# A change to a kernel

A Trainium2 kernel in raw Bass. Each change is traced through the code before it is run; then its result is given, and at the end why.

## The kernel

This version passes the check below.

~~~python
import concourse.bass as bass
from concourse import mybir
from contextlib import ExitStack
F32 = mybir.dt.float32
F32R = mybir.dt.float32r
BF16 = mybir.dt.bfloat16
I32 = mybir.dt.int32
ALU = mybir.AluOpType
ACT = mybir.ActivationFunctionType
AX = mybir.AxisListType
P = 128
LANES = 2
HALF_STEPS = 2
QUAD_STEPS = 2 * HALF_STEPS
COLS = HALF_STEPS * LANES * P
HOLD = 2.0 ** 100
def gru_kernel(nc, item_his, seq_lens, embedding, gate_kernel, gate_bias, cand_kernel, cand_bias, out):
    B, T = item_his.shape
    N_ITEMS, D = embedding.shape
    H = cand_bias.shape[0]
    GROUPS = B // P
    assert GROUPS == 4 and H == P and 2 * D == P
    STEPS = 2 * T + 4 * QUAD_STEPS
    MASK_BLOCKS = -(-STEPS // P)
    REC = T + 2
    MAX_TURN = T // QUAD_STEPS + 1
    MAX_QUADS = MAX_TURN + T // QUAD_STEPS
    TURN_BITS = MAX_TURN.bit_length()
    QUAD_SHIFT = QUAD_STEPS.bit_length() - 1
    COPY_BITS = 4
    EARLY = 3 * HALF_STEPS
    assert EARLY <= 2 * QUAD_STEPS
    TURN_BLOCKS = -(-(MAX_QUADS + 2) // P)
    sorted_dram = nc.dram_tensor("sorted_dram", [B, REC], I32, kind="Internal").ap()
    ended_dram = nc.dram_tensor("ended_dram", [MASK_BLOCKS * P, LANES * P], BF16, kind="Internal").ap()
    turn_dram = nc.dram_tensor("turn_dram", [TURN_BLOCKS * P, LANES * P], I32, kind="Internal").ap()
    ctx = ExitStack()
    with ctx:
        def sb(name, shape, dt):
            return ctx.enter_context(nc.sbuf_tensor(name, shape, dt))
        def pb(name):
            return ctx.enter_context(nc.psum_tensor(name, [P, COLS], F32))
        def sem(name):
            return ctx.enter_context(nc.semaphore(name))
        len_row_i = sb("len_row_i", [P, B], I32)
        key_row = sb("key_row", [P, B], F32)
        number_row = sb("number_row", [P, B], F32)
        records = sb("records", [P, GROUPS, REC], I32)
        wrap = sb("wrap", [P, GROUPS, T], F32)
        number_col = sb("number_col", [P, GROUPS], F32)
        key_col = sb("key_col", [P, GROUPS], F32)
        above = sb("above", [P, B], F32)
        rank_f = sb("rank_f", [P, GROUPS], F32)
        ranked = sb("ranked", [P, GROUPS, REC], I32)
        items = sb("items", [P, LANES, STEPS], I32)
        shifted = sb("shifted", [P, LANES, STEPS], I32)
        early_items = sb("early_items", [P, LANES, EARLY], I32)
        turns_first = sb("turns_first", [P, LANES], I32)
        turn_col = sb("turn_col", [P, LANES], I32)
        turn_col_1 = sb("turn_col_1", [P, LANES], I32)
        turn_col_f = sb("turn_col_f", [P, LANES], F32)
        turn_bits = sb("turn_bits", [P, TURN_BITS, LANES], I32)
        before_turn = sb("before_turn", [P, LANES, T], I32)
        upper = sb("upper", [P, GROUPS], F32)
        place_f = sb("place_f", [P, GROUPS], F32)
        place_i = sb("place_i", [P, GROUPS], I32)
        to_place = sb("to_place", [P, GROUPS, B], F32)
        len_wide = sb("len_wide", [P, GROUPS, P], F32)
        early_f = sb("early_f", [P, GROUPS, EARLY + 1], F32)
        early = sb("early", [P, GROUPS, EARLY + 1], I32)
        mirror = sb("mirror", [P, GROUPS], F32)
        len_f = sb("len_f", [P, GROUPS], F32)
        ones = sb("ones", [P, P], F32)
        zeros = sb("zeros", [P, P], F32)
        ident = sb("ident", [P, P], F32)
        len_row = sb("len_row", [P, GROUPS, P], F32)
        len_up = sb("len_up", [P, GROUPS, P], I32)
        quad_row = sb("quad_row", [P, GROUPS, P], I32)
        turn_step = sb("turn_step", [P, LANES, P], F32)
        column_quads = sb("column_quads", [P, LANES, P], F32)
        most = sb("most", [P, 1], F32)
        counts = sb("counts", [P, 1], I32)
        second_end = sb("second_end", [P, LANES, P], F32)
        step_col = sb("step_col", [P, MASK_BLOCKS], F32)
        first_over = [sb(f"first_over{i}", [P, LANES, P], F32) for i in range(2)]
        past_turn = [sb(f"past_turn{i}", [P, LANES, P], F32) for i in range(2)]
        second_on = [sb(f"second_on{i}", [P, LANES, P], F32) for i in range(2)]
        ended = sb("ended", [P, MASK_BLOCKS, LANES * P], BF16)
        turns = sb("turns", [P, TURN_BLOCKS, LANES * P], I32)
        w_x = sb("w_x", [P, 3 * H], F32)
        w_x_hi = sb("w_x_hi", [P, 3 * H], F32R)
        w_x_lo = sb("w_x_lo", [P, 3 * H], F32R)
        w_h = sb("w_h", [P, 3 * H], F32)
        bias_row = sb("bias_row", [1, 3 * H], F32)
        bias_rest = sb("bias_rest", [1, 2, 3 * H], F32)
        bias_part = sb("bias_part", [1, 4, 3 * H], BF16)
        bias_w = sb("bias_w", [4, 3 * H], BF16)
        turn_now = sb("turn_now", [P, LANES, P], I32)
        item_now = [sb(f"item_now{j}", [P, 4], I32) for j in range(2)]
        x_raw = [sb(f"x_raw{j}", [P, 4, D], F32) for j in range(2)]
        x_split = [sb(f"x_split{j}", [P, 4, 2, D], F32) for j in range(2)]
        x_parts = [sb(f"x_parts{j}", [P, COLS], F32R) for j in range(2)]
        aux = [sb(f"aux{j}", [4, COLS], BF16) for j in range(2)]
        h = [sb(f"h{l}", [P, P], F32) for l in range(LANES)]
        r_gate = [sb(f"r_gate{l}", [P, P], F32) for l in range(LANES)]
        u_gate = [sb(f"u_gate{l}", [P, P], F32) for l in range(LANES)]
        rh = [sb(f"rh{l}", [P, P], F32) for l in range(LANES)]
        fresh = [sb(f"fresh{l}", [P, P], F32) for l in range(LANES)]
        kept = [sb(f"kept{l}", [P, P], F32) for l in range(LANES)]
        cand = [sb(f"cand{l}", [P, P], F32) for l in range(LANES)]
        first_final = [sb(f"first_final{l}", [P, P], F32) for l in range(LANES)]
        final_rows = sb("final_rows", [P, GROUPS, H], F32)
        RC = [[pb(f"RC{l}{j}") for j in range(2)] for l in range(LANES)]
        U = [pb(f"U{l}") for l in range(LANES)]
        xT = [pb(f"xT{j}") for j in range(2)]
        s_in_len = sem("in_len")
        s_in_his = sem("in_his")
        s_in_w = sem("in_w")
        s_in_bias = sem("in_bias")
        s_bias_rows = sem("bias_rows")
        s_const = sem("const")
        s_pool = sem("pool_chain")
        s_dve = sem("dve_chain")
        s_w_hi = sem("w_x_hi_ready")
        s_w_lo = sem("w_x_lo_ready")
        s_bias = sem("bias_parts_ready")
        s_ends = sem("ends_ready")
        s_cleared = sem("first_final_cleared")
        s_ended_rest = sem("ended_rest_ready")
        s_rank = sem("rank_ready")
        s_scattered = sem("scattered")
        s_ranked = sem("ranked_landed")
        s_to_place = sem("to_place_ready")
        s_lens = sem("lens_spread")
        s_counts = sem("counts_ready")
        s_early = sem("early_items_ready")
        s_items = sem("items_ready")
        s_ended = sem("ended_ready")
        s_ended_out = sem("ended_stored")
        s_aux = sem("aux_ready")
        s_item_now = sem("item_now_ready")
        s_item_seen = sem("item_now_seen")
        s_x = [sem(f"x_landed{j}") for j in range(2)]
        s_end = [sem(f"ended_landed{j}") for j in range(2)]
        s_xT = sem("xT_ready")
        s_hi = sem("hi_ready")
        s_lo = sem("lo_ready")
        s_parts = sem("x_parts_ready")
        s_xu = sem("x_update_done")
        s_h = [sem(f"h_ready{l}") for l in range(LANES)]
        s_rpre = [sem(f"r_pre{l}") for l in range(LANES)]
        s_upre = [sem(f"u_pre{l}") for l in range(LANES)]
        s_cpre = [sem(f"c_pre{l}") for l in range(LANES)]
        s_r = [sem(f"r_gate{l}") for l in range(LANES)]
        s_u = [sem(f"u_gate{l}") for l in range(LANES)]
        s_c = [sem(f"c_ready{l}") for l in range(LANES)]
        s_rh = [sem(f"rh_ready{l}") for l in range(LANES)]
        s_kept = [sem(f"kept_ready{l}") for l in range(LANES)]
        s_fresh = [sem(f"fresh_ready{l}") for l in range(LANES)]
        s_zeroed = sem("turned_zeroed")
        s_turns = sem("turns_ready")
        s_turns_out = sem("turns_stored")
        s_turn = sem("turn_landed")
        s_turn_seen = sem("turn_seen")
        s_final = sem("final_transposed")
        s_rows = sem("final_rows_ready")
        s_act = sem("act_table")
        s_out = sem("out_stored")
        s_loads_over = sem("loads_over")
        block = ctx.enter_context(nc.Block())
        def pair(lane):
            return slice(lane * HALF_STEPS * P, (lane + 1) * HALF_STEPS * P)
        def r_col(step):
            return slice(step * P, (step + 1) * P)
        def c_col(step):
            return r_col(HALF_STEPS + step)
        def quads(eng):
            eng.wait_ge(s_counts, 1)
            return eng.value_load(counts[0:1, 0:1], min_val=1, max_val=MAX_QUADS)
        def ended_block(eng, i, link, blk):
            now = step_col[:, blk:blk + 1]
            firsts = slice(0, LANES)
            eng.tensor_scalar(first_over[i][:, :, :], len_row[:, firsts, :], now, None, ALU.is_le)
            link(eng.tensor_scalar(past_turn[i][:, :, :], turn_step[:, :, :], now, None, ALU.is_le))
            link(eng.tensor_tensor(second_on[i][:, :, :], past_turn[i][:, :, :], first_over[i][:, :, :], ALU.subtract))
            link(eng.tensor_scalar(past_turn[i][:, :, :], second_end[:, :, :], now, None, ALU.is_le))
            return eng.tensor_tensor(ended[:, blk, :].rearrange("p (l b) -> p l b", l=LANES),
                                     past_turn[i][:, :, :], second_on[i][:, :, :], ALU.subtract)
        @block.sync
        def _(sp):
            lens_1 = seq_lens.rearrange("(o b) -> o b", o=1)
            sp.dma_start(len_row_i[:, :], lens_1.to_broadcast([P, B])).then_inc(s_in_len, 16)
            sp.dma_start(records[:, :, T], seq_lens.rearrange("(p g) -> p g", g=GROUPS),
                         allow_slow_non_contiguous=True).then_inc(s_in_len, 16)
            sp.dma_start(records[:, :, 0:T], item_his.rearrange("(p g) t -> p g t", g=GROUPS)).then_inc(s_in_his, 16)
            for half in range(2):
                rows = slice(half * D, half * D + D)
                sp.dma_start(w_x[rows, 0:2 * H], gate_kernel[0:D, :]).then_inc(s_in_w, 16)
                sp.dma_start(w_x[rows, 2 * H:3 * H], cand_kernel[0:D, :]).then_inc(s_in_w, 16)
            sp.dma_start(w_h[:, 0:2 * H], gate_kernel[D:D + H, :]).then_inc(s_in_w, 16)
            sp.dma_start(w_h[:, 2 * H:3 * H], cand_kernel[D:D + H, :]).then_inc(s_in_w, 16)
            sp.dma_start(bias_row[:, 0:2 * H], gate_bias.rearrange("(o b) -> o b", o=1)).then_inc(s_in_bias, 16)
            sp.dma_start(bias_row[:, 2 * H:3 * H], cand_bias.rearrange("(o b) -> o b", o=1)).then_inc(s_in_bias, 16)
            sp.wait_ge(s_scattered, 16 * GROUPS)
            sp.dma_start(ranked[:, :, :], sorted_dram.rearrange("(g p) c -> p g c", p=P)).then_inc(s_ranked, 16)
            sp.wait_ge(s_bias, 1)
            for row in range(4):
                sp.dma_start(bias_w[row:row + 1, :], bias_part[0:1, row, :]).then_inc(s_bias_rows, 16)
            def store_ended(blk):
                sp.dma_start(ended_dram[blk * P:(blk + 1) * P, :], ended[:, blk, :]).then_inc(s_ended_out, 16)
            def store_turns(blk):
                sp.wait_ge(s_turns, blk + 1)
                sp.dma_start(turn_dram[blk * P:(blk + 1) * P, :], turns[:, blk, :]).then_inc(s_turns_out, 16)
            def load_turn(quad):
                row = turn_dram[bass.ds(quad, 1), :]
                sp.dma_start(turn_now[:, :, :].rearrange("p l b -> p (l b)"),
                             row.to_broadcast([P, LANES * P])).then_inc(s_turn, 16)
            def load_ended(j, first_step):
                rows = ended_dram[bass.ds(first_step, HALF_STEPS), :].rearrange("s (l b) -> l s b", l=LANES)
                sp.dma_start(aux[j][3:4, :].rearrange("o (l s b) -> o l s b", l=LANES, b=P),
                             rows.unsqueeze(0)).then_inc(s_end[j], 16)
            sp.wait_ge(s_ended, 1)
            store_ended(0)
            store_turns(0)
            sp.wait_ge(s_aux, 1)
            sp.wait_ge(s_ended_out, 16)
            load_ended(0, 0)
            load_ended(1, HALF_STEPS)
            sp.wait_ge(s_turns_out, 16)
            load_turn(1)
            for blk in range(1, TURN_BLOCKS):
                store_turns(blk)
            for blk in range(1, MASK_BLOCKS):
                sp.wait_ge(s_ended_rest, blk)
                store_ended(blk)
            n = quads(sp)
            sp.wait_ge(s_ended_out, 16 * MASK_BLOCKS)
            sp.wait_ge(s_turns_out, 16 * TURN_BLOCKS)
            with sp.Fori(0, n) as q:
                for j in range(2):
                    sp.wait_ge(s_xu, 2 * q + j + 1)
                    load_ended(j, q * QUAD_STEPS + QUAD_STEPS + j * HALF_STEPS)
                sp.wait_ge(s_zeroed, q + 1)
                load_turn(q + 2)
            sp.wait_ge(s_end[0], 16 * n + 16)
            sp.wait_ge(s_end[1], 16 * n + 16)
            sp.wait_ge(s_turn, 16 * n + 16)
            sp.sem_inc(s_loads_over, 1)
        @block.gpsimd
        def _(pool):
            nc.gpsimd.iota(number_row[:, :], pattern=[[1, B]], base=0, channel_multiplier=0,
                           allow_small_or_imprecise_dtypes=True).then_inc(s_const, 1)
            nc.gpsimd.iota(number_col[:, :], pattern=[[1, GROUPS]], base=0, channel_multiplier=GROUPS,
                           allow_small_or_imprecise_dtypes=True).then_inc(s_const, 1)
            nc.gpsimd.iota(records[:, :, T + 1], pattern=[[1, GROUPS]], base=0,
                           channel_multiplier=GROUPS).then_inc(s_const, 1)
            chain = [0]
            def link(ins):
                chain[0] += 1
                ins.then_inc(s_pool, 1)
                pool.wait_ge(s_pool, chain[0])
            link(nc.gpsimd.memset(ident[:, :], 0.0))
            nc.gpsimd.affine_select(out=ident[:, :], in_=ident[:, :], compare_op=ALU.not_equal, fill=1.0,
                                    base=0, pattern=[[-1, P]], channel_multiplier=1).then_inc(s_const, 1)
            nc.gpsimd.memset(zeros[:, :], 0.0)
            nc.gpsimd.memset(ones[:, :], 1.0).then_inc(s_const, 1)
            nc.gpsimd.iota(step_col[:, :], pattern=[[P, MASK_BLOCKS]], base=0, channel_multiplier=1,
                           allow_small_or_imprecise_dtypes=True).then_inc(s_const, 1)
            for j in range(2):
                last = nc.gpsimd.memset(aux[j][:, :], 1.0)
            last.then_inc(s_aux, 1)
            nc.gpsimd.memset(items[:, :, :].rearrange("p l s -> p (l s)"), 0)
            nc.gpsimd.memset(shifted[:, :, :].rearrange("p l s -> p (l s)"), 0).then_inc(s_const, 1)
            link(nc.gpsimd.memset(bias_part[0:1, 3, :], 0.0))
            link(nc.gpsimd.memset(bias_part[0:1, 3, H:2 * H], HOLD))
            for l in range(LANES):
                nc.gpsimd.memset(h[l][:, :], 0.0).then_inc(s_h[l], 1)
                last = nc.gpsimd.memset(first_final[l][:, :], 0.0)
            last.then_inc(s_cleared, 1)
            for g in range(GROUPS):
                pool.wait_ge(s_rank, g + 1)
                pool.indirect_dma_start(sorted_dram[:, :], bass.IndirectOffsetOnAxis(place_i[:, g:g + 1], 0),
                                        records[:, g, :], None).then_inc(s_scattered, 16)
            def gather(j, k, table, first_step):
                now = nc.gpsimd.tensor_copy(item_now[j][:, :].rearrange("p (l s) -> p l s", l=LANES),
                                            table[:, :, bass.ds(first_step, HALF_STEPS)])
                now.then_inc(s_item_now, 1)
                pool.wait_ge(s_item_now, k + 1)
                pool.sem_inc(s_item_seen, 1)
                for c in range(4):
                    pool.indirect_dma_start(x_raw[j][:, c, :], None, embedding[:, :],
                                            bass.IndirectOffsetOnAxis(item_now[j][:, c:c + 1], 0)).then_inc(s_x[j], 16)
            pool.wait_ge(s_in_bias, 32)
            link(nc.gpsimd.tensor_copy(bias_part[0:1, 0, :], bias_row[:, :]))
            link(nc.gpsimd.tensor_tensor(bias_rest[:, 0, :], bias_row[:, :], bias_part[0:1, 0, :], ALU.subtract))
            link(nc.gpsimd.tensor_copy(bias_part[0:1, 1, :], bias_rest[:, 0, :]))
            link(nc.gpsimd.tensor_tensor(bias_rest[:, 1, :], bias_rest[:, 0, :], bias_part[0:1, 1, :], ALU.subtract))
            nc.gpsimd.tensor_copy(bias_part[0:1, 2, :], bias_rest[:, 1, :]).then_inc(s_bias, 1)
            pool.wait_ge(s_early, 1)
            gather(0, 0, early_items, 0)
            gather(1, 1, early_items, HALF_STEPS)
            pool.wait_ge(s_lo, 1)
            gather(0, 2, early_items, 2 * HALF_STEPS)
            pool.wait_ge(s_ends, 1)
            for blk in range(1, MASK_BLOCKS):
                ended_block(nc.gpsimd, 1, link, blk).then_inc(s_ended_rest, 1)
                pool.wait_ge(s_ended_rest, blk)
            n = quads(pool)
            pool.wait_ge(s_items, 1)
            with pool.Fori(0, n) as q:
                for j in range(2):
                    pool.wait_ge(s_lo, 2 * q + j + 2)
                    gather(1 - j, 2 * q + j + 3, items, q * QUAD_STEPS + (j + 3) * HALF_STEPS)
            for g in range(GROUPS):
                pool.wait_ge(s_rows, g + 1)
                pool.indirect_dma_start(out[:, :], bass.IndirectOffsetOnAxis(ranked[:, g, T + 1:T + 2], 0),
                                        final_rows[:, g, :], None).then_inc(s_out, 16)
            pool.wait_ge(s_out, 16 * GROUPS)
        @block.tensor
        def _(pe):
            for g in range(GROUPS):
                pe.wait_ge(s_to_place, g + 1)
                last = nc.tensor.matmul(xT[1][:, :], len_wide[:, g, :], to_place[:, g, :],
                                        start=g == 0, stop=g == GROUPS - 1)
            last.then_inc(s_lens, 1)
            for to in range(GROUPS):
                cols = slice(to * (EARLY + 1), (to + 1) * (EARLY + 1))
                for g in range(GROUPS):
                    last = nc.tensor.matmul(xT[0][:, cols], to_place[:, g, to * P:(to + 1) * P], early_f[:, g, :],
                                            start=to + g == 0, stop=True, skip_group_check=True)
            last.then_inc(s_lens, 1)
            pe.wait_ge(s_bias_rows, 64)
            pe.wait_ge(s_w_lo, 1)
            n = quads(pe)
            def transposes(j, lane):
                for c in range(lane * HALF_STEPS, (lane + 1) * HALF_STEPS):
                    rows = x_split[j][:, c, :, :].rearrange("b t d -> b (t d)")
                    last = nc.tensor.transpose(xT[j][:, c * P:(c + 1) * P], rows, ident[:, :])
                return last
            def x_side(out_cols, gate, lane, j, start):
                w = slice(gate * H, (gate + 1) * H)
                nc.tensor.matmul(out_cols, w_x_hi[:, w], x_parts[j][:, pair(lane)], start=start, stop=False,
                                 skip_group_check=True)
                nc.tensor.matmul(out_cols, w_x_lo[:, w], x_parts[j][:, pair(lane)], start=False, stop=False,
                                 skip_group_check=True)
                return nc.tensor.matmul(out_cols, bias_w[:, w], aux[j][:, pair(lane)], start=False, stop=False,
                                        skip_group_check=True)
            def x_reset(j, lane):
                return x_side(RC[lane][j][:, 0:HALF_STEPS * P], 0, lane, j, True)
            def x_candidate(j, lane):
                return x_side(RC[lane][j][:, HALF_STEPS * P:], 2, lane, j, False)
            def x_update(j, lane):
                return x_side(U[lane][:, 0:HALF_STEPS * P], 1, lane, j, True)
            def x_wait(j, k, ended_landed):
                pe.wait_ge(s_parts, LANES * k + LANES)
                pe.wait_ge(s_end[j], ended_landed)
            def recur(out_cols, gate, operand):
                w = slice(gate * H, (gate + 1) * H)
                return nc.tensor.matmul(out_cols, w_h[:, w], operand, start=False, stop=True, skip_group_check=True)
            def reset(j, step, lane, s):
                pe.wait_ge(s_h[lane], s + 1)
                recur(RC[lane][j][:, r_col(step)], 0, h[lane][:, :]).then_inc(s_rpre[lane], 1)
            def update(step, lane):
                recur(U[lane][:, r_col(step)], 1, h[lane][:, :]).then_inc(s_upre[lane], 1)
            def candidate(j, step, lane, s):
                pe.wait_ge(s_rh[lane], s + 1)
                recur(RC[lane][j][:, c_col(step)], 2, rh[lane][:, :]).then_inc(s_cpre[lane], 1)
            for k in range(2):
                pe.wait_ge(s_lo, k + 1)
                transposes(k, 0)
                transposes(k, 1).then_inc(s_xT, 1)
            x_wait(0, 0, 16)
            for l in range(LANES):
                x_reset(0, l)
                x_candidate(0, l)
            reset(0, 0, 0, 0)
            with pe.Fori(0, n) as q:
                for j in range(2):
                    i = 1 - j
                    k = 2 * q + j
                    s = q * QUAD_STEPS + j * HALF_STEPS
                    x_update(j, 0)
                    update(0, 0)
                    candidate(j, 0, 0, s)
                    x_wait(i, k + 1, (q + j + 1) * 16)
                    x_reset(i, 0)
                    reset(j, 0, 1, s)
                    x_update(j, 1).then_inc(s_xu, 1)
                    update(0, 1)
                    pe.wait_ge(s_lo, k + 3)
                    transposes(j, 0)
                    reset(j, 1, 0, s + 1)
                    candidate(j, 0, 1, s)
                    update(1, 0)
                    transposes(j, 1).then_inc(s_xT, 1)
                    x_reset(i, 1)
                    candidate(j, 1, 0, s + 1)
                    x_candidate(i, 0)
                    reset(j, 1, 1, s + 1)
                    update(1, 1)
                    x_candidate(i, 1)
                    reset(i, 0, 0, s + 2)
                    candidate(j, 1, 1, s + 1)
            for l in range(LANES):
                pe.wait_ge(s_h[l], n * QUAD_STEPS + 1)
            pe.wait_ge(s_parts, LANES * (2 * n + 2))
            for g, state in enumerate((first_final[0], first_final[1], h[0], h[1])):
                nc.tensor.transpose(xT[1][:, g * P:(g + 1) * P], state[:, :], ident[:, :]).then_inc(s_final, 1)
        @block.scalar
        def _(act):
            def high_part(j, k, landed, transposed):
                act.wait_ge(s_x[j], landed)
                act.wait_ge(s_xT, transposed)
                nc.scalar.copy(x_split[j][:, :, 0, :].bitcast(F32R), x_raw[j][:, :, :]).then_inc(s_hi, 1)
            def operand(j, lane, k):
                act.wait_ge(s_xT, k + 1)
                nc.scalar.copy(x_parts[j][:, pair(lane)], xT[j][:, pair(lane)]).then_inc(s_parts, 1)
            def reset(j, step, lane, s):
                act.wait_ge(s_rpre[lane], s + 1)
                nc.scalar.activation(r_gate[lane][:, :], RC[lane][j][:, r_col(step)], ACT.Sigmoid).then_inc(s_r[lane], 1)
            def update(step, lane, s):
                act.wait_ge(s_upre[lane], s + 1)
                nc.scalar.activation(u_gate[lane][:, :], U[lane][:, r_col(step)], ACT.Sigmoid).then_inc(s_u[lane], 1)
            def candidate(j, step, lane, s):
                act.wait_ge(s_cpre[lane], s + 1)
                nc.scalar.activation(cand[lane][:, :], RC[lane][j][:, c_col(step)], ACT.Tanh).then_inc(s_c[lane], 1)
            act.wait_ge(s_const, 5)
            nc.scalar.activation(r_gate[0][:, 0:1], ones[:, 0:1], ACT.Sigmoid).then_inc(s_act, 1)
            act.wait_ge(s_in_w, 96)
            nc.scalar.copy(w_x_hi[:, :], w_x[:, :]).then_inc(s_w_hi, 1)
            n = quads(act)
            high_part(0, 0, 64, 0)
            high_part(1, 1, 64, 0)
            high_part(0, 2, 128, 1)
            for k in range(2):
                for lane in range(LANES):
                    operand(k, lane, k)
            reset(0, 0, 0, 0)
            with act.Fori(0, n) as q:
                for j in range(2):
                    i = 1 - j
                    k = 2 * q + j
                    s = q * QUAD_STEPS + j * HALF_STEPS
                    update(0, 0, s)
                    candidate(j, 0, 0, s)
                    high_part(i, k + 3, (q + j + 2) * 64, k + 2)
                    reset(j, 0, 1, s)
                    update(0, 1, s)
                    reset(j, 1, 0, s + 1)
                    candidate(j, 0, 1, s)
                    update(1, 0, s + 1)
                    operand(j, 0, k + 2)
                    candidate(j, 1, 0, s + 1)
                    operand(j, 1, k + 2)
                    reset(j, 1, 1, s + 1)
                    update(1, 1, s + 1)
                    reset(i, 0, 0, s + 2)
                    candidate(j, 1, 1, s + 1)
        @block.vector
        def _(dve):
            chain = [0]
            def link(ins):
                chain[0] += 1
                ins.then_inc(s_dve, 1)
                dve.wait_ge(s_dve, chain[0])
            dve.wait_ge(s_in_len, 32)
            dve.wait_ge(s_const, 3)
            top = float(T)
            for g_len, g_num, key in ((len_row_i[:, :], number_row[:, :], key_row[:, :]),
                                      (records[:, :, T], number_col[:, :], key_col[:, :])):
                link(nc.vector.tensor_scalar(key, g_len, top, 0.0, ALU.min, ALU.max))
                if g_len.shape[1] == GROUPS:
                    link(nc.vector.tensor_copy(early_f[:, :, EARLY], key))
                link(nc.vector.scalar_tensor_tensor(key, key, float(B), g_num, ALU.mult, ALU.subtract))
            for g in range(GROUPS):
                link(nc.vector.tensor_scalar(above[:, :], key_row[:, :], key_col[:, g:g + 1], None, ALU.is_gt,
                                             ALU.add, accum_out=rank_f[:, g:g + 1]))
            link(nc.vector.tensor_scalar(upper[:, :], rank_f[:, :], float(B // 2), None, ALU.is_ge))
            link(nc.vector.tensor_scalar(mirror[:, :], rank_f[:, :], -2.0, float(B + B // 2 - 1), ALU.mult, ALU.add))
            link(nc.vector.tensor_tensor(mirror[:, :], mirror[:, :], upper[:, :], ALU.mult))
            nc.vector.tensor_tensor(place_i[:, :], rank_f[:, :], mirror[:, :], ALU.add)
            nc.vector.tensor_tensor(place_f[:, :], rank_f[:, :], mirror[:, :], ALU.add)
            dve.wait_ge(s_in_his, 16)
            for g in range(GROUPS):
                his = records[:, g, 0:T]
                link(nc.vector.tensor_scalar(wrap[:, g, :], his, 0.0, float(N_ITEMS), ALU.is_lt, ALU.mult))
                link(nc.vector.tensor_tensor(wrap[:, g, :], wrap[:, g, :], his, ALU.add))
                nc.vector.tensor_scalar(his, wrap[:, g, :], 0.0, float(N_ITEMS - 1), ALU.max,
                                        ALU.min).then_inc(s_rank, 1)
            dve.wait_ge(s_rank, GROUPS)
            dve.wait_ge(s_const, 6)
            nc.vector.tensor_copy(early_f[:, :, 0:EARLY], records[:, :, 0:EARLY])
            for g in range(GROUPS):
                nc.vector.tensor_scalar(len_wide[:, g, :], ones[:, :], early_f[:, g, EARLY:EARLY + 1], None, ALU.mult)
                nc.vector.tensor_scalar(to_place[:, g, :], number_row[:, :], place_f[:, g:g + 1], None,
                                        ALU.is_equal).then_inc(s_to_place, 1)
            dve.wait_ge(s_w_hi, 1)
            nc.vector.tensor_tensor(w_x_lo[:, :], w_x[:, :], w_x_hi[:, :].bitcast(F32),
                                    ALU.subtract).then_inc(s_w_lo, 1)
            dve.wait_ge(s_lens, 1)
            first, second = slice(0, LANES), slice(LANES, 2 * LANES)
            spread = xT[1][:, :].rearrange("p (g b) -> p g b", g=GROUPS)
            nc.vector.tensor_scalar(len_up[:, first, :], spread[:, first, :], float(QUAD_STEPS), None, ALU.add)
            nc.vector.tensor_scalar(len_up[:, second, :], spread[:, second, :], float(QUAD_STEPS - 1), None, ALU.add)
            link(nc.vector.tensor_copy(len_row[:, :, :], spread))
            dve.wait_ge(s_lens, 2)
            link(nc.vector.tensor_copy(early[:, :, :], xT[0][:, 0:GROUPS * (EARLY + 1)].rearrange(
                "p (g c) -> p g c", g=GROUPS)))
            nc.vector.tensor_copy(early_items[:, :, :], early[:, first, 0:EARLY])
            link(nc.vector.tensor_scalar(turn_col_1[:, :], early[:, first, EARLY], QUAD_SHIFT, None,
                                         ALU.logical_shift_right))
            nc.vector.tensor_scalar(turn_col[:, :], turn_col_1[:, :], 1.0, None, ALU.add)
            link(nc.vector.tensor_scalar(turns_first[:, :], turn_col_1[:, :], 0.0, None, ALU.is_equal))
            nc.vector.copy_predicated(early_items[:, :, QUAD_STEPS:],
                                      turns_first[:, :].unsqueeze(2).to_broadcast([P, LANES, EARLY - QUAD_STEPS]),
                                      early[:, second, 0:EARLY - QUAD_STEPS]).then_inc(s_early, 1)
            for k in range(TURN_BITS):
                nc.vector.tensor_scalar(turn_bits[:, k, :], turn_col[:, :], k, 1,
                                        ALU.logical_shift_right, ALU.bitwise_and)
            link(nc.vector.tensor_scalar(turn_col_f[:, :], turn_col[:, :], float(QUAD_STEPS), None, ALU.mult))
            for l in range(LANES):
                link(nc.vector.tensor_scalar(before_turn[:, l, :], number_row[:, 0:T], turn_col_f[:, l:l + 1], None, ALU.is_lt))
            link(nc.vector.tensor_scalar(quad_row[:, :, :], len_up[:, :, :], QUAD_SHIFT, None, ALU.logical_shift_right))
            turn_row = quad_row[:, first, :]
            nc.vector.tensor_scalar(turn_step[:, :, :], turn_row, float(QUAD_STEPS), None, ALU.mult)
            link(nc.vector.tensor_tensor(column_quads[:, :, :], turn_row, quad_row[:, second, :], ALU.add))
            link(nc.vector.reduce_max(most[:, :], column_quads[:, :, :], AX.XY))
            nc.vector.tensor_copy(counts[:, :], most[:, :]).then_inc(s_counts, 1)
            nc.vector.tensor_tensor(second_end[:, :, :], len_row[:, second, :], turn_step[:, :, :],
                                    ALU.add).then_inc(s_ends, 1)
            dve.wait_ge(s_ends, 1)
            def turns_block(blk):
                nc.vector.tensor_scalar(turns[:, blk, :].rearrange("p (l b) -> p l b", l=LANES), turn_row,
                                        step_col[:, blk:blk + 1], None, ALU.is_equal).then_inc(s_turns, 1)
            def low_part(j, k):
                dve.wait_ge(s_hi, k + 1)
                nc.vector.tensor_tensor(x_split[j][:, :, 1, :], x_raw[j][:, :, :], x_split[j][:, :, 0, :],
                                        ALU.subtract).then_inc(s_lo, 1)
            ended_block(nc.vector, 0, link, 0).then_inc(s_ended, 1)
            for blk in range(TURN_BLOCKS):
                turns_block(blk)
            dve.wait_ge(s_ranked, 16)
            dve.wait_ge(s_const, 7)
            src, reach = ranked[:, second, 0:T], T
            for k in range(TURN_BITS):
                shift = QUAD_STEPS << k
                bit = turn_bits[:, k, :].unsqueeze(2)
                if k < COPY_BITS:
                    dst = items if k % 2 == (COPY_BITS - 1) % 2 else shifted
                    link(nc.vector.tensor_copy(dst[:, :, 0:reach], src[:, :, 0:reach]))
                    link(nc.vector.copy_predicated(dst[:, :, shift:shift + reach], bit.to_broadcast([P, LANES, reach]),
                                                   src[:, :, 0:reach]))
                    src = dst
                else:
                    to = min(STEPS, reach + shift)
                    while to > shift:
                        begin = max(shift, (to - 1) // shift * shift)
                        link(nc.vector.copy_predicated(items[:, :, begin:to], bit.to_broadcast([P, LANES, to - begin]),
                                                       items[:, :, begin - shift:to - shift]))
                        to = begin
                reach = min(STEPS, reach + shift)
                if k == 1:
                    low_part(0, 0)
                if k == COPY_BITS:
                    low_part(1, 1)
            nc.vector.copy_predicated(items[:, :, 0:T], before_turn[:, :, :], ranked[:, first, 0:T]).then_inc(s_items, 1)
            dve.wait_ge(s_cleared, 1)
            def reset(lane, s):
                dve.wait_ge(s_r[lane], s + 1)
                nc.vector.tensor_tensor(rh[lane][:, :], r_gate[lane][:, :], h[lane][:, :],
                                        ALU.mult).then_inc(s_rh[lane], 1)
            def keep(lane, s):
                dve.wait_ge(s_u[lane], s + 1)
                nc.vector.tensor_tensor(kept[lane][:, :], u_gate[lane][:, :], h[lane][:, :],
                                        ALU.mult).then_inc(s_kept[lane], 1)
            def turn(lane, s):
                dve.wait_ge(s_h[lane], s + 1)
                dve.wait_ge(s_kept[lane], s + 1)
                dve.sem_inc(s_turn_seen, 1)
                nc.vector.copy_predicated(first_final[lane][:, :], turn_now[:, lane, :], h[lane][:, :])
                return nc.vector.copy_predicated(kept[lane][:, :], turn_now[:, lane, :], zeros[:, :])
            def blend(lane, s):
                dve.wait_ge(s_c[lane], s + 1)
                nc.vector.scalar_tensor_tensor(fresh[lane][:, :], u_gate[lane][:, :], 1.0, cand[lane][:, :],
                                               ALU.subtract, ALU.mult).then_inc(s_fresh[lane], 1)
            def new_state(lane, s):
                dve.wait_ge(s_fresh[lane], s + 1)
                nc.vector.tensor_tensor(h[lane][:, :], kept[lane][:, :], fresh[lane][:, :],
                                        ALU.subtract).then_inc(s_h[lane], 1)
            n = quads(dve)
            low_part(0, 2)
            reset(0, 0)
            with dve.Fori(0, n) as q:
                for j in range(2):
                    for step in range(HALF_STEPS):
                        s = q * QUAD_STEPS + j * HALF_STEPS + step
                        last = j == 1 and step == HALF_STEPS - 1
                        keep(0, s)
                        if last:
                            dve.wait_ge(s_turn, 16 * q + 16)
                            turn(0, s)
                        blend(0, s)
                        new_state(0, s)
                        reset(1, s)
                        keep(1, s)
                        if last:
                            turn(1, s).then_inc(s_zeroed, 1)
                        if j != step:
                            low_part(1 - j, 2 * q + j + 3)
                        reset(0, s + 1)
                        blend(1, s)
                        new_state(1, s)
            dve.wait_ge(s_final, GROUPS)
            for g in range(GROUPS):
                nc.vector.tensor_copy(final_rows[:, g, :], xT[1][:, g * P:(g + 1) * P]).then_inc(s_rows, 1)
_INS = ["r_item_his", "r_seq_lens", "L0_rec_embedding", "L0_rec_gate_kernel", "L0_rec_gate_bias",
        "L0_rec_cand_kernel", "L0_rec_cand_bias"]
def kernel(**inputs):
    import numpy as _np
    import concourse.bacc as _bacc
    from concourse import mybir as _mybir
    from concourse.bass_utils import run_bass_kernel_spmd as _run
    nc = _bacc.Bacc("TRN2", target_bir_lowering=False, num_devices=1)
    arrays, args = {}, []
    for name in _INS:
        a = _np.ascontiguousarray(inputs[name])
        arrays[f"in_{name}_dram"] = a
        args.append(nc.dram_tensor(f"in_{name}_dram", a.shape, _mybir.dt.from_np(a.dtype), kind="ExternalInput").ap())
    shape = (inputs["r_item_his"].shape[0], inputs["L0_rec_cand_bias"].shape[0])
    args.append(nc.dram_tensor("out_0_dram", shape, _mybir.dt.float32, kind="ExternalOutput").ap())
    gru_kernel(nc, *args)
    r = _run(nc, [arrays], core_ids=[0])
    return r.results[0]["out_0_dram"]
~~~

## The check

Each version is built for the chip and then run in the instruction-level simulator with its race detector on. The run must end, and the outputs must be finite and agree with the reference within bounds. A version can fail by a data race, a semaphore race, a deadlock, NaN or inf, wrong values, a read of memory that it has not written, or a refusal by the build. The simulator fills memory that was never written with NaN and refuses most reads of bytes that still belong to an earlier tile.

## Change 1, to the kernel above

~~~diff
--- before.py
+++ after.py
@@ -64,9 +64,12 @@
         upper = sb("upper", [P, GROUPS], F32)
         place_f = sb("place_f", [P, GROUPS], F32)
         place_i = sb("place_i", [P, GROUPS], I32)
-        to_place = sb("to_place", [P, GROUPS, B], F32)
-        len_wide = sb("len_wide", [P, GROUPS, P], F32)
+        to_place = sb("to_place", [P, GROUPS, B], BF16)
+        len_wide = sb("len_wide", [P, GROUPS, P], BF16)
         early_f = sb("early_f", [P, GROUPS, EARLY + 1], F32)
+        early_rest = sb("early_rest", [P, GROUPS, EARLY + 1], F32)
+        early_part = sb("early_part", [P, GROUPS, 3, EARLY + 1], BF16)
+        early_sum = sb("early_sum", [P, GROUPS, 3, EARLY + 1], F32)
         early = sb("early", [P, GROUPS, EARLY + 1], I32)
         mirror = sb("mirror", [P, GROUPS], F32)
         len_f = sb("len_f", [P, GROUPS], F32)
@@ -82,9 +85,8 @@
         counts = sb("counts", [P, 1], I32)
         second_end = sb("second_end", [P, LANES, P], F32)
         step_col = sb("step_col", [P, MASK_BLOCKS], F32)
-        first_over = [sb(f"first_over{i}", [P, LANES, P], F32) for i in range(2)]
-        past_turn = [sb(f"past_turn{i}", [P, LANES, P], F32) for i in range(2)]
-        second_on = [sb(f"second_on{i}", [P, LANES, P], F32) for i in range(2)]
+        first_over = sb("first_over", [P, MASK_BLOCKS, LANES * P], F32)
+        second_on = sb("second_on", [P, MASK_BLOCKS, LANES * P], F32)
         ended = sb("ended", [P, MASK_BLOCKS, LANES * P], BF16)
         turns = sb("turns", [P, TURN_BLOCKS, LANES * P], I32)
         w_x = sb("w_x", [P, 3 * H], F32)
@@ -126,13 +128,13 @@
         s_bias = sem("bias_parts_ready")
         s_ends = sem("ends_ready")
         s_cleared = sem("first_final_cleared")
-        s_ended_rest = sem("ended_rest_ready")
         s_rank = sem("rank_ready")
         s_scattered = sem("scattered")
         s_ranked = sem("ranked_landed")
         s_to_place = sem("to_place_ready")
         s_lens = sem("lens_spread")
         s_counts = sem("counts_ready")
+        s_early_parts = sem("early_parts_ready")
         s_early = sem("early_items_ready")
         s_items = sem("items_ready")
         s_ended = sem("ended_ready")
@@ -177,15 +179,6 @@
         def quads(eng):
             eng.wait_ge(s_counts, 1)
             return eng.value_load(counts[0:1, 0:1], min_val=1, max_val=MAX_QUADS)
-        def ended_block(eng, i, link, blk):
-            now = step_col[:, blk:blk + 1]
-            firsts = slice(0, LANES)
-            eng.tensor_scalar(first_over[i][:, :, :], len_row[:, firsts, :], now, None, ALU.is_le)
-            link(eng.tensor_scalar(past_turn[i][:, :, :], turn_step[:, :, :], now, None, ALU.is_le))
-            link(eng.tensor_tensor(second_on[i][:, :, :], past_turn[i][:, :, :], first_over[i][:, :, :], ALU.subtract))
-            link(eng.tensor_scalar(past_turn[i][:, :, :], second_end[:, :, :], now, None, ALU.is_le))
-            return eng.tensor_tensor(ended[:, blk, :].rearrange("p (l b) -> p l b", l=LANES),
-                                     past_turn[i][:, :, :], second_on[i][:, :, :], ALU.subtract)
         @block.sync
         def _(sp):
             lens_1 = seq_lens.rearrange("(o b) -> o b", o=1)
@@ -231,7 +224,7 @@
             for blk in range(1, TURN_BLOCKS):
                 store_turns(blk)
             for blk in range(1, MASK_BLOCKS):
-                sp.wait_ge(s_ended_rest, blk)
+                sp.wait_ge(s_ended, blk + 1)
                 store_ended(blk)
             n = quads(sp)
             sp.wait_ge(s_ended_out, 16 * MASK_BLOCKS)
@@ -301,10 +294,6 @@
             gather(1, 1, early_items, HALF_STEPS)
             pool.wait_ge(s_lo, 1)
             gather(0, 2, early_items, 2 * HALF_STEPS)
-            pool.wait_ge(s_ends, 1)
-            for blk in range(1, MASK_BLOCKS):
-                ended_block(nc.gpsimd, 1, link, blk).then_inc(s_ended_rest, 1)
-                pool.wait_ge(s_ended_rest, blk)
             n = quads(pool)
             pool.wait_ge(s_items, 1)
             with pool.Fori(0, n) as q:
@@ -324,9 +313,11 @@
                                         start=g == 0, stop=g == GROUPS - 1)
             last.then_inc(s_lens, 1)
             for to in range(GROUPS):
-                cols = slice(to * (EARLY + 1), (to + 1) * (EARLY + 1))
+                cols = slice(to * 3 * (EARLY + 1), (to + 1) * 3 * (EARLY + 1))
+                if to == 0:
+                    pe.wait_ge(s_early_parts, 1)
                 for g in range(GROUPS):
-                    last = nc.tensor.matmul(xT[0][:, cols], to_place[:, g, to * P:(to + 1) * P], early_f[:, g, :],
+                    last = nc.tensor.matmul(xT[0][:, cols], to_place[:, g, to * P:(to + 1) * P], early_part[:, g, :, :].rearrange("p t c -> p (t c)"),
                                             start=to + g == 0, stop=True, skip_group_check=True)
             last.then_inc(s_lens, 1)
             pe.wait_ge(s_bias_rows, 64)
@@ -489,11 +480,16 @@
                                         ALU.min).then_inc(s_rank, 1)
             dve.wait_ge(s_rank, GROUPS)
             dve.wait_ge(s_const, 6)
-            nc.vector.tensor_copy(early_f[:, :, 0:EARLY], records[:, :, 0:EARLY])
+            link(nc.vector.tensor_copy(early_f[:, :, 0:EARLY], records[:, :, 0:EARLY]))
             for g in range(GROUPS):
                 nc.vector.tensor_scalar(len_wide[:, g, :], ones[:, :], early_f[:, g, EARLY:EARLY + 1], None, ALU.mult)
                 nc.vector.tensor_scalar(to_place[:, g, :], number_row[:, :], place_f[:, g:g + 1], None,
                                         ALU.is_equal).then_inc(s_to_place, 1)
+            link(nc.vector.tensor_copy(early_part[:, :, 0, :], early_f[:, :, :]))
+            link(nc.vector.tensor_tensor(early_rest[:, :, :], early_f[:, :, :], early_part[:, :, 0, :], ALU.subtract))
+            link(nc.vector.tensor_copy(early_part[:, :, 1, :], early_rest[:, :, :]))
+            nc.vector.tensor_tensor(early_part[:, :, 2, :], early_rest[:, :, :], early_part[:, :, 1, :],
+                                    ALU.subtract).then_inc(s_early_parts, 1)
             dve.wait_ge(s_w_hi, 1)
             nc.vector.tensor_tensor(w_x_lo[:, :], w_x[:, :], w_x_hi[:, :].bitcast(F32),
                                     ALU.subtract).then_inc(s_w_lo, 1)
@@ -504,8 +500,10 @@
             nc.vector.tensor_scalar(len_up[:, second, :], spread[:, second, :], float(QUAD_STEPS - 1), None, ALU.add)
             link(nc.vector.tensor_copy(len_row[:, :, :], spread))
             dve.wait_ge(s_lens, 2)
-            link(nc.vector.tensor_copy(early[:, :, :], xT[0][:, 0:GROUPS * (EARLY + 1)].rearrange(
-                "p (g c) -> p g c", g=GROUPS)))
+            link(nc.vector.tensor_copy(early_sum[:, :, :, :], xT[0][:, 0:GROUPS * 3 * (EARLY + 1)].rearrange(
+                "p (g t c) -> p g t c", g=GROUPS, t=3)))
+            link(nc.vector.tensor_tensor(early_rest[:, :, :], early_sum[:, :, 1, :], early_sum[:, :, 2, :], ALU.add))
+            link(nc.vector.tensor_tensor(early[:, :, :], early_rest[:, :, :], early_sum[:, :, 0, :], ALU.add))
             nc.vector.tensor_copy(early_items[:, :, :], early[:, first, 0:EARLY])
             link(nc.vector.tensor_scalar(turn_col_1[:, :], early[:, first, EARLY], QUAD_SHIFT, None,
                                          ALU.logical_shift_right))
@@ -529,6 +527,23 @@
             nc.vector.tensor_tensor(second_end[:, :, :], len_row[:, second, :], turn_step[:, :, :],
                                     ALU.add).then_inc(s_ends, 1)
             dve.wait_ge(s_ends, 1)
+            def ended_blocks(begin, end):
+                for stage in range(3):
+                    for blk in range(begin, end):
+                        now = step_col[:, blk:blk + 1]
+                        over, on = first_over[:, blk, :], second_on[:, blk, :]
+                        if stage == 0:
+                            last = nc.vector.tensor_scalar(over, len_row[:, first, :].rearrange("p l b -> p (l b)"),
+                                                           now, None, ALU.is_le)
+                        elif stage == 1:
+                            last = nc.vector.scalar_tensor_tensor(on, turn_step[:, :, :].rearrange("p l b -> p (l b)"),
+                                                                  now, over, ALU.is_le, ALU.subtract)
+                        else:
+                            nc.vector.scalar_tensor_tensor(ended[:, blk, :],
+                                                           second_end[:, :, :].rearrange("p l b -> p (l b)"),
+                                                           now, on, ALU.is_le, ALU.subtract).then_inc(s_ended, 1)
+                    if stage < 2:
+                        link(last)
             def turns_block(blk):
                 nc.vector.tensor_scalar(turns[:, blk, :].rearrange("p (l b) -> p l b", l=LANES), turn_row,
                                         step_col[:, blk:blk + 1], None, ALU.is_equal).then_inc(s_turns, 1)
@@ -536,9 +551,10 @@
                 dve.wait_ge(s_hi, k + 1)
                 nc.vector.tensor_tensor(x_split[j][:, :, 1, :], x_raw[j][:, :, :], x_split[j][:, :, 0, :],
                                         ALU.subtract).then_inc(s_lo, 1)
-            ended_block(nc.vector, 0, link, 0).then_inc(s_ended, 1)
+            ended_blocks(0, 1)
             for blk in range(TURN_BLOCKS):
                 turns_block(blk)
+            ended_blocks(1, MASK_BLOCKS)
             dve.wait_ge(s_ranked, 16)
             dve.wait_ge(s_const, 7)
             src, reach = ranked[:, second, 0:T], T
~~~

### Trace

**1. Hunks in order.**
- `to_place`, `len_wide` become BF16; `early_rest`, `early_part` (BF16), `early_sum` are new.
- `first_over`, `second_on` become one tensor each, indexed by block; `past_turn` goes.
- `s_ended_rest` goes, `s_early_parts` comes.
- The shared `ended_block` goes.
- SP waits `s_ended` at `blk + 1` for the later stores.
- Pool loses its wait on `s_ends` and its mask blocks.
- PE spreads three parts: 21 columns per group in `xT[0]`, after a wait on `s_early_parts`.
- DVE links the `early_f` copy and writes the parts.
- DVE reads the sums back and adds them.
- DVE gains `ended_blocks`, called for (0, 1) and (1, MASK_BLOCKS).

**2. Lengths in bf16.** Does `len_wide` lose a length? `ones * early_f[:, g, EARLY]` is an integer in 0..T, and bf16 holds every integer up to 256. T is not printed. `low_part(1, 1)` runs only at `k == COPY_BITS`, so TURN_BITS is at least 5 and T at least 60. `number_row[:, 0:T]` keeps T at or below 512. With T = 200, MAX_TURN is 51, TURN_BITS is 6, and every length is exact. For a T over 256 odd lengths would round. The printed lines leave that range open, so it remains a residual risk. `to_place` holds only 0 and 1, exact.

**3. The three-way split.** Is an item number recovered? Part 0 is f rounded to 8 significant bits. The fp32 difference `early_rest` is exact and, for f below 2^24, at most 2^15 in size. Part 1 takes 8 bits of that, and the remainder is at most 2^7, so part 2 is exact in bf16. Example: f = 100001 lies where the bf16 step is 512, so part 0 = 99840, rest = 161, part 1 = 161, part 2 = 0. Each one-hot matmul selects one row with fp32 accumulation. `early_sum` 1 + 2 and then + 0 are exact integers, and the write to I32 of an integral value is safe. The length column goes the same way.

**4. Ordering of the split on DVE.** Each of the first three instructions is in `link`, so it has completed before its reader starts. The `early_f` copy is now linked too. Column EARLY was written earlier by a linked copy. The last subtraction carries `then_inc(s_early_parts, 1)`. PE waits for 1 before the first read of `early_part`, which covers all three parts because the earlier ones were waited for before the last was issued. All 21 columns of each g are written: `0:EARLY` and `EARLY` give 7, times 3.

**5. Can PE and DVE block each other?** PE issues the length matmuls after `s_to_place` 1..4, then waits for `s_early_parts`. DVE increments that before its waits on `s_w_hi` and `s_lens`. No cycle forms here.

**6. Matmul operands.** `len_wide[:, g, :]` [128,128] and `to_place[:, g, :]` [128,512] are both bf16, with 512 fp32 output columns, one bank. In the second set the stationary operand is a bf16 128-column slice and the moving one is `early_part[:, g]`, 21 contiguous elements starting at 42g bytes, which is 2-byte aligned as the Trainium skill's SBUF page demands. No mixed pair remains.

**7. The bank `xT[0]`.** Columns run 0–20, 21–41, 42–62, 63–83. Only to = 0, g = 0 has `start`. By the Trainium skill's PSUM page it clears the bank's bits. Each later group's first matmul (to = 1, g = 0) meets clear bits in columns 21–41 and overwrites; g = 1..3 add. The groups use disjoint columns. DVE reads exactly 0..83 viewed as g=4, t=3, c=7, the order `(t c)` in which the moving operand was laid out. That read follows `s_lens` at 2. PE's transpose into `xT[0]` waits for `s_lo` 1, which DVE gives much later. Meanwhile DVE reads `xT[1]`, another bank.

**8. Reuse of `early_rest`.** Could the second write overtake the read by the last split instruction? DVE has no link on that one. But `s_lens` 2 comes from PE only after `s_early_parts`, and DVE waits for it before the sums, so the old read is complete. The sum copy, the first addition and the second are each linked before their readers; `early_items` and `turn_col_1` read `early` after a link.

**9. Mask arithmetic.** The old value is (second_end ≤ now) − ((turn_step ≤ now) − (len ≤ now)). Stage 1 computes `(turn_step is_le now) − over`, stage 2 `(second_end is_le now) − on`: equal. The argument order matches that in `blend`. The `[P, 1]` fp32 scalar is legal. `len_row[:, first, :]` merges to 256 contiguous elements, and `first` is assigned before the call.

**10. Stages and links.** For (0, 1): over 0, link, on 0, link, ended 0. With T = 200, STEPS = 416 and MASK_BLOCKS = 4, so (1, 4) gives over 1, 2, 3, a link on 3, on 1, 2, 3, a link on 3, ended 1, 2, 3. Is over 1 complete when on 1 reads it? The Trainium skill calls VectorE's queue strict FIFO and says a held next op starts after the pipe empties. The wait itself is on a later instruction of that same engine, and over 3 finishing implies over 1 finished. Each block owns its slice, so no buffer is reused. With T ≥ 60, STEPS ≥ 136 and the second range is never empty, so `last` is always bound.

**11. Inputs of the masks.** `len_row` is linked; `turn_step` and `second_end` are behind `dve.wait_ge(s_ends, 1)`; `step_col` is the sixth `s_const` increment, and DVE waited for 6.

**12. SP.** `s_ended` now counts 1, 2, 3, 4 from one engine in order; SP waits 1, then 2, 3, 4, each before the matching store. The total `16 * MASK_BLOCKS` still holds. DVE reaches these blocks before its wait on `s_ranked`, so it needs nothing that SP does after them.

**13. Pool.** Did the removed section order anything else? `quads` waits for `s_counts`, the loop for `s_items`; `item_now[0]` is rewritten only after `s_lo` 1, and `item_now[1]` after `s_lo` 2. Each `s_lo` implies that the gather landed through `s_x` and `s_hi`. Its own `s_pool` chain counts only the remaining calls. No use of `s_ended_rest` or `past_turn` is left.

**14. Space.** `to_place` and `len_wide` give back 5120 bytes; the early tensors take 616. Masks go from 6144 to 8192 at four blocks. The total shrinks.

**15. Weighing.** The riskiest new access is PE's read of `early_part`, closed by `pe.wait_ge(s_early_parts, 1)`; the reuse of `early_rest` is closed by `dve.wait_ge(s_lens, 2)`. What remains is a T over 256, or the detector's view of the batched stages. The forecast is a pass.

Verdict before the run: it passes the check (chance of passing: 88 in 100).

### Result

The version passed the check.

## Why change 1 passed

A near version failed with a data race:

~~~text
RaceCondition: Single-core race (core 0)
READ(early_f) without proper synchronization with prior op WRITE(early_f) which is DVE instruction #27, but this READ is only synchronized with DVE instructions through #26.
Prior Instruction I-742 : DVE TensorCopy wait:S[const]>=6 out=[dt.float32@early_f_set:[[28, 128], [7, 4], [1, 6]]] in=[dt.int32@records_set:[[1032, 128], [258, 4], [1, 6]]] 
Current Instruction I-751 : DVE TensorCopy out=[dt.bfloat16@early_part_set:[[84, 128], [21, 4], [1, 7]]] in=[dt.float32@early_f_set:[[28, 128], [1, 28]]]  update:S[dve_chain]++1
~~~

From that version to this one:

~~~diff
--- before.py
+++ after.py
@@ -481,5 +481,5 @@
             dve.wait_ge(s_rank, GROUPS)
             dve.wait_ge(s_const, 6)
-            nc.vector.tensor_copy(early_f[:, :, 0:EARLY], records[:, :, 0:EARLY])
+            link(nc.vector.tensor_copy(early_f[:, :, 0:EARLY], records[:, :, 0:EARLY]))
             for g in range(GROUPS):
                 nc.vector.tensor_scalar(len_wide[:, g, :], ones[:, :], early_f[:, g, EARLY:EARLY + 1], None, ALU.mult)
~~~

The likeliest break was the new DVE read of `early_f`. In the passing kernel the copy into `early_f[:, :, 0:EARLY]` needed no `link`: DVE itself read only column EARLY, from an earlier linked copy, and PE read the rest after `s_to_place`, incremented by later DVE instructions. This version casts all of `early_f` into `early_part[:, :, 0, :]` on DVE itself.

The near version lacks only the `link` around that copy. The message names the pair: I-742 writes six columns, I-751 reads all 28 elements, and the read is synchronized only through #26 while the writer is #27. With `link(...)`, DVE waits on `s_dve` for the copy.

The rule behind the message: a DVE read of bytes DVE wrote needs a wait or an explicit drain covering the writer. The VectorE page also calls a same-engine read after write unsafe without a semaphore, but says one intervening op removes the staleness it measured. Eight compute instructions stand between this pair, so harm on a chip from the near version is unlikely (not run).

Elsewhere, links cover the split and the mask stages, `pe.wait_ge(s_early_parts, 1)` orders the parts for PE, and `dve.wait_ge(s_lens, 2)` orders the reuse of `early_rest`. The message's 258-element records give T = 256, so every length is exact in bf16.

The trace in hindsight. The forecast was right. Step 4 decided it, with "The `early_f` copy is now linked too", though step 15 ranked the PE read of `early_part` as riskier. Step 2 rested on an unprinted T. The message settles it: REC is 258, so T is 256, TURN_BITS 7, STEPS 528 and MASK_BLOCKS 5. Steps 10 and 14 used T = 200 only as an example; with five blocks the masks take 10240 bytes, and the total still falls, by 5120 − 616 − 4096 = 408 bytes. The pass also settles the doubt about the detector and the batched stages: one link after the last instruction of a stage covered the earlier ones.

To carry over. When a change adds a reader on the same VectorE queue to a buffer that only another engine read before, check that a semaphore wait on that queue covers the last write of every column the new reader takes.
